# Selected-LSTM step reworked: output-gate products split into their own PSUM bank, candidate gate packed beside the forget gate, per-quadrant completion counts, next guess prefetched

A Trainium2 kernel in raw Bass, reviewed for correctness before it was run.

## The reference

~~~python
import numpy as np
import jax
import jax.numpy as jnp
def _softmax(x, axis=-1):
    return jax.nn.softmax(x, axis=axis)
def _gelu(x):
    return jax.nn.gelu(x, approximate=True)
def _silu(x):
    return jax.nn.silu(x)
def _sigmoid(x):
    return jax.nn.sigmoid(x)
def _layernorm(x, axis=-1, eps=1e-05):
    m = jnp.mean(x, axis=axis, keepdims=True)
    v = jnp.var(x, axis=axis, keepdims=True)
    return (x - m) / jnp.sqrt(v + eps)
def _scatter_add(tgt, idx, src, axis=0):
    return tgt.at[idx].add(src)
def _segment_sum(src, seg, n):
    return jax.ops.segment_sum(src, seg, n)
kernel_name = 'mk_gnn_ffn_d1_gnn_r8_6375b1'
def setup_inputs(seed: int=0):
    np.random.seed(seed)
    _w = jnp.asarray
    def _rec_inputs():
        import jax
        import jax.numpy as jnp
        _gk = jax.random.key(seed)
        x = 7.22e-05 + 1 * jax.random.normal(jax.random.fold_in(_gk, 1), (1250, 512), jnp.float32)
        _s = jax.random.randint(jax.random.fold_in(_gk, 2), (10000,), 0, 1250, jnp.int32)
        _d = jax.random.randint(jax.random.fold_in(_gk, 3), (10000,), 0, 1250, jnp.int32)
        _loop = jnp.arange(1250, dtype=jnp.int32)
        src = jnp.concatenate([_s, _d, _loop])
        dst = jnp.concatenate([_d, _s, _loop])
        _o = jnp.argsort(dst, stable=True)
        src = src[_o]
        dst = dst[_o]
        edge_weight = jax.random.uniform(jax.random.fold_in(_gk, 12), (21250,), jnp.float32, 0.0, 0.999994)
        return (x, src, dst, edge_weight)
    x, src, dst, edge_weight = _rec_inputs()
    def _L0_gnn_setup():
        import jax, jax.numpy as jnp
        import numpy as np
        N = 2048
        D = 512
        NNZ = 20480
        NUM_ITERS = 10
        key = jax.random.key(seed)
        k1, k2, k3, k4 = jax.random.split(key, 4)
        x = jax.random.normal(k1, (N, D), dtype=jnp.float32)
        edge_val = jax.random.uniform(k2, (NNZ,), dtype=jnp.float32)
        edge_row = jnp.sort(jax.random.randint(k3, (NNZ,), 0, N, dtype=jnp.int32))
        edge_col = jax.random.randint(k4, (NNZ,), 0, N, dtype=jnp.int32)
        alpha = jnp.zeros((1,), dtype=jnp.float32)
        beta = jnp.zeros((1,), dtype=jnp.float32)
        sigma = jnp.ones((1,), dtype=jnp.float32)
        return {'x': x, 'alpha': alpha, 'beta': beta, 'sigma': sigma, 'edge_val': edge_val, 'edge_row': edge_row, 'edge_col': edge_col, 'num_iters': NUM_ITERS}
    _L0_gnn_all = _L0_gnn_setup()
    _L0_gnn_in = {k: v for k, v in _L0_gnn_all.items() if k in ('alpha', 'beta', 'sigma')}
    del _L0_gnn_all
    def _L0_ffn_setup():
        import jax, jax.numpy as jnp
        import numpy as np
        B, T, I, H, S = (64, 128, 512, 512, 4)
        def _lstm_activate(gates, c):
            i, f, g, o = jnp.split(gates, 4, axis=-1)
            c_new = jax.nn.sigmoid(f) * c + jax.nn.sigmoid(i) * jnp.tanh(g)
            h_new = jax.nn.sigmoid(o) * jnp.tanh(c_new)
            return (h_new, c_new)
        key = jax.random.key(seed)
        ks = jax.random.split(key, 7)
        sc_i = 1.0 / np.sqrt(I)
        sc_h = 1.0 / np.sqrt(H)
        x = jax.random.normal(ks[0], (B, T, I), jnp.float32)
        W_ih = jax.random.normal(ks[1], (S, 4 * H, I), jnp.float32) * sc_i
        W_hh = jax.random.normal(ks[2], (S, 4 * H, H), jnp.float32) * sc_h
        b_ih = jax.random.normal(ks[3], (S, 4 * H), jnp.float32) * sc_h
        b_hh = jax.random.normal(ks[4], (S, 4 * H), jnp.float32) * sc_h
        W_sel = jax.random.normal(ks[5], (S, 2 * H + I), jnp.float32) * sc_h
        b_sel = jax.random.normal(ks[6], (S,), jnp.float32) * sc_h
        return {'x': x, 'W_ih': W_ih, 'W_hh': W_hh, 'b_ih': b_ih, 'b_hh': b_hh, 'W_sel': W_sel, 'b_sel': b_sel}
    _L0_ffn_all = _L0_ffn_setup()
    _L0_ffn_in = {k: v for k, v in _L0_ffn_all.items() if k in ('W_ih', 'W_hh', 'b_ih', 'b_hh', 'W_sel', 'b_sel')}
    del _L0_ffn_all
    return {'x': x, 'src': src, 'dst': dst, 'edge_weight': edge_weight, 'L0_gnn_alpha': _L0_gnn_in['alpha'], 'L0_gnn_beta': _L0_gnn_in['beta'], 'L0_gnn_sigma': _L0_gnn_in['sigma'], 'L0_ffn_W_ih': _L0_ffn_in['W_ih'], 'L0_ffn_W_hh': _L0_ffn_in['W_hh'], 'L0_ffn_b_ih': _L0_ffn_in['b_ih'], 'L0_ffn_b_hh': _L0_ffn_in['b_hh'], 'L0_ffn_W_sel': _L0_ffn_in['W_sel'], 'L0_ffn_b_sel': _L0_ffn_in['b_sel']}
def reference(x, src, dst, edge_weight, L0_gnn_alpha, L0_gnn_beta, L0_gnn_sigma, L0_ffn_W_ih, L0_ffn_W_hh, L0_ffn_b_ih, L0_ffn_b_hh, L0_ffn_W_sel, L0_ffn_b_sel):
    import jax
    import jax.numpy as jnp
    def _L0_gnn_ref(x, alpha, beta, sigma, edge_val, edge_row, edge_col, num_iters):
        import jax, jax.numpy as jnp
        import numpy as np
        N = 2048
        D = 512
        NNZ = 20480
        NUM_ITERS = 10
        n = x.shape[0]
        xn = x * jax.lax.rsqrt(jnp.maximum(jnp.sum(x * x, axis=1, keepdims=True), 1e-12))
        sim_e = jnp.sum(xn[edge_row] * xn[edge_col], axis=-1)
        sim_e = jnp.where(edge_row == edge_col, 0.0, sim_e)
        s = jnp.exp(sigma[0])
        sigma_sq = 2.0 * s * s
        sim_e = jnp.exp(sim_e / (2.0 * sigma_sq))
        sup = edge_val * sim_e
        normalize = jax.ops.segment_sum(sup, edge_row, num_segments=n)
        a = jnp.exp(alpha[0])
        b = jnp.exp(beta[0])
        denom = b + normalize[:, None] * a + a
        def step(out, _):
            Ax = jax.ops.segment_sum(sup[:, None] * out[edge_col], edge_row, num_segments=n)
            out = (x * b + (Ax + out) * a) / denom
            return (out, None)
        out, _ = jax.lax.scan(step, x, None, length=num_iters)
        return out
    def _L0_ffn_ref(x, W_ih, W_hh, b_ih, b_hh, W_sel, b_sel):
        import jax, jax.numpy as jnp
        import numpy as np
        B, T, I, H, S = (64, 128, 512, 512, 4)
        def _lstm_activate(gates, c):
            i, f, g, o = jnp.split(gates, 4, axis=-1)
            c_new = jax.nn.sigmoid(f) * c + jax.nn.sigmoid(i) * jnp.tanh(g)
            h_new = jax.nn.sigmoid(o) * jnp.tanh(c_new)
            return (h_new, c_new)
        Bx, Tx, Ix = x.shape
        Sx, fourH, _ = W_ih.shape
        Hx = fourH // 4
        c0 = jnp.zeros((Bx, Hx), x.dtype)
        g0 = x[:, 0] @ W_ih[0].T + b_ih[0] + b_hh[0]
        h, c = _lstm_activate(g0, c0)
        def step(carry, x_t):
            h, c = carry
            sel_in = jnp.concatenate([h, c, x_t], axis=-1)
            logits = sel_in @ W_sel.T + b_sel
            onehot = jax.nn.one_hot(jnp.argmax(logits, axis=-1), Sx, dtype=x_t.dtype)
            g_all = jnp.einsum('bi,sgi->bsg', x_t, W_ih) + jnp.einsum('bh,sgh->bsg', h, W_hh) + b_ih + b_hh
            g = jnp.einsum('bsg,bs->bg', g_all, onehot)
            h2, c2 = _lstm_activate(g, c)
            return ((h2, c2), h2)
        xs = jnp.swapaxes(x[:, 1:], 0, 1)
        (_, _), hs = jax.lax.scan(step, (h, c), xs)
        outputs = jnp.concatenate([h[:, None], jnp.swapaxes(hs, 0, 1)], axis=1)
        return outputs
    x = x + _L0_gnn_ref(_layernorm(x, axis=-1), L0_gnn_alpha, L0_gnn_beta, L0_gnn_sigma, edge_weight, src, dst, 10)
    x = x + _L0_ffn_ref(_layernorm(x, axis=-1)[None], L0_ffn_W_ih, L0_ffn_W_hh, L0_ffn_b_ih, L0_ffn_b_hh, L0_ffn_W_sel, L0_ffn_b_sel)[0]
    return x
_drawn_inputs = setup_inputs
def setup_inputs(seed=0):
    import zlib
    import numpy as np
    out = dict(_drawn_inputs(seed))
    spreads = {}
    factors = {}
    for name, (base, spread) in spreads.items():
        noise = np.random.default_rng([zlib.crc32(name.encode()), seed]).standard_normal(out[name].shape)
        drawn = base * np.exp(spread * noise) if base else spread * noise
        out[name] = jnp.asarray(drawn.astype(out[name].dtype))
    for name, factor in factors.items():
        out[name] = (out[name] * factor).astype(out[name].dtype)
    return out
~~~

## The kernel before

This version passed the check below.

Parts that the change does not touch are left out, as marked.

~~~python
import concourse.bass as bass
from concourse import mybir
from contextlib import ExitStack
def gnn_then_selected_lstm(
    nc: bass.Bass,
    x: bass.AP,
    src_main: bass.AP,
    src_tail: bass.AP,
    dst_main: bass.AP,
    dst_tail: bass.AP,
    ew_main: bass.AP,
    ew_tail: bass.AP,
    scalars: bass.AP,
    w_ih: bass.AP,
    w_hh: bass.AP,
    b_ih: bass.AP,
    b_hh: bass.AP,
    w_sel_state: bass.AP,
    w_sel_x: bass.AP,
    out: bass.AP,
):
    f32, f16, i32, u32 = mybir.dt.float32, mybir.dt.float16, mybir.dt.int32, mybir.dt.uint32
    ALU, ACT, AX = mybir.AluOpType, mybir.ActivationFunctionType, mybir.AxisListType
    P = 128
    N, D = x.shape
    RT = -(-N // P)
    NP = RT * P
    LAST = N - (RT - 1) * P
    KC = D // P
    S = w_sel_x.shape[2]
    G = 4
    SUB = D // P
    EC = src_main.shape[1]
    ET = src_tail.shape[0]
    NQ = 4
    ECP = -(-(EC + 1) // NQ) * NQ
    NN = NP * NP
    CW = NN // P + 1
    ITERS = 10
    COLS = [(c, min(512, NP - c)) for c in range(0, NP, 512)]
    TB = 250
    SG = S * G
    CHUNKS = (N // TB - 1) * SG
    TG = 25
    NBLK = N // TG
    EPS = 1e-5
    WARM = 5
    A, B = 11, 13
    MS, OS = 15, 11
    GATE_SCALE = float(2 ** (A + B + 1))
    WB = 4
    WIT = S * KC * 2 // WB
    adj = [nc.dram_tensor(f"adjacency_{b}", (P * CW,), f32, kind="Internal").ap() for b in range(2)]
    gx_dram = nc.dram_tensor("gate_inputs", (SG, P, N, SUB), f32, kind="Internal").ap()
    lx_dram = nc.dram_tensor("logit_inputs", (NP, S), f32, kind="Internal").ap()
    pick_dram = nc.dram_tensor("guessed_sets", (NP,), i32, kind="Internal").ap()
    x1_dram = nc.dram_tensor("x1_rows", (NP, D), f32, kind="Internal").ap()
    ctx = ExitStack()
    with ctx:
        def sb(name, shape, dt, where=ctx):
            return where.enter_context(nc.sbuf_tensor(name, shape, dt))
        def sem(name):
            return ctx.enter_context(nc.semaphore(name))
# ... lines 64 to 85 left out
        with ExitStack() as graph:
            X = sb("X", [P, RT, D], f32, graph)
# ... lines 88 to 116 left out
        adj_words = Adj[:, :, :].rearrange("p t n -> p (t n)")
        XB = adj_words[:, 0:RT * D].rearrange("p (t d) -> p t d", t=RT)
        T = adj_words[:, RT * D:2 * RT * D].rearrange("p (t d) -> p t d", t=RT)
        inv_b = sim[:, 0, :]
        WH = sb("WH", [P, S * KC, 2, 4, D], f16)
        with ExitStack() as project:
            wst = sb("wst", [P, WB, 2, D], f32, project)
            wih = sb("wih", [P, G, KC, D], f32, project)
            gstage = sb("gstage", [P, 2, TB, SUB], f32, project)
        gateT = sb("gateT", [P, G * SUB, 33], f32)
        gates = sb("gates", [P, G * SUB], f32)
        acts = sb("acts", [P, G * SUB + SUB], f32)
        cprod = sb("cprod", [P, 2 * SUB], f32)
        osig = sb("osig", [P, SUB], f32)
        tanc = sb("tanc", [P, SUB], f32)
        hfull = sb("hfull", [P, SUB], f32)
        hparts = sb("hparts", [P, SUB, 17], f16)
        lx_now = sb("lx_now", [P, S], f32)
        owsel = sb("owsel", [P, SUB, S], f32)
        wselT = sb("wselT", [P, 2 * SUB, S], f32)
        lmax = sb("lmax", [1, 1], f32)
        lmark = sb("lmark", [1, S], f32)
        pick = sb("pick", [1, 1], i32)
        hist = xT
        gblk = sb("gblk", [P, 2, SG, TG, SUB], f32)
        wih_next = sb("wih_next", [P, SUB, KC, P], f32)
        gx_next = sb("gx_next", [P, 2, TB, SUB], f32)
        lx_row = sb("lx_row", [1, NP, S], f32)
        pick_row = sb("pick_row", [1, NP], i32)
        x1_t = wih_next[:, 0:2, :, :].rearrange("p b k n -> p b (k n)")
        out_t = wih_next[:, 2:4, :, :].rearrange("p b k n -> p b (k n)")
        ps = ctx.enter_context(nc.psum_tensor("ps", [P, 8, 512], f32))
        gate_ps = ps[:, 0, :]
        logit_ps = ps[0:1, 1, 0:S]
        seal_ps = ps[0:1, 2, 0:1]
        unit_ps = ps[:, 3, 0:TB]
        x_in = sem("x_in")
        square_ready = sem("square_ready")
        root_ready = sem("root_ready")
        edges_in = sem("edges_in")
        adj_zeroed = sem("adj_zeroed")
        places_free = [sem(f"places_free{b}") for b in range(NQ)]
        small_in = sem("small_in")
        zero_set = sem("zero_set")
# ... lines 161 to 216 left out
        owsel_ready = sem("owsel_ready")
        lx_set = sem("lx_set")
        logits_mm = sem("logits_mm")
        lmax_ready = sem("lmax_ready")
        lmark_ready = sem("lmark_ready")
        pick_ready = sem("pick_ready")
        scatter_seen = sem("scatter_seen")
        stage_seen = sem("stage_seen")
        pick_seen = sem("pick_seen")
        gates_mm = sem("gates_mm")
        turned = sem("turned")
        gx_set = sem("gx_set")
        gates_ready = sem("gates_ready")
        acts_ready = sem("acts_ready")
        cprod_ready = sem("cprod_ready")
        osig_ready = sem("osig_ready")
        c_ready = sem("c_ready")
        tanc_ready = sem("tanc_ready")
        h_full = sem("h_full")
# ... lines 236 to 239 left out
        EIT = ECP // NQ
        NCH = len(COLS)
        TQ = [(q, min(4, RT - q)) for q in range(0, RT, 4)]
        NTQ = KC * len(TQ)
        block = ctx.enter_context(nc.Block())
        @block.sync
        def _(sp):
# ... lines 247 to 260 left out
            sp.dma_start(lx_dram.rearrange("(t p) s -> p t s", p=P), lx_t[:, :, :]).then_inc(lx_out, 16)
            sp.dma_start(pick_dram.rearrange("(t p) -> p t", p=P), pick_t[:, :], allow_slow_non_contiguous=True).then_inc(lx_out, 16)
            sp.wait_ge(x1_out, 16)
            sp.wait_ge(graph_free, 1)
# ... lines 265 to 275 left out
            with sp.Fori(0, S - 1) as s:
                for g in range(G):
                    sp.wait_ge(proj_mm, sp.snap(s * (G * SUB) + (g + 1) * SUB))
                    sp.dma_start(wih[:, g, :, :].rearrange("p k n -> p (k n)"),
                                 w_ih[:, bass.ds(s + 1, 1), g, :].rearrange("p a n -> p (a n)")).then_inc(wih_in[g], 16)
                    store(s, g)
            for g in range(G):
# ... lines 283 to 287 left out
            sp.dma_start(lx_row[0:1, :, :], lx_dram.rearrange("(a t) s -> a t s", a=1)).then_inc(rows_in, 16)
            sp.dma_start(pick_row[0:1, :], pick_dram.rearrange("(a t) -> a t", a=1)).then_inc(rows_in, 16)
            for b in range(2):
                sp.dma_start(gblk[:, b, :, :, :].rearrange("p s t c -> p s (t c)"),
# ... lines 292 to 297 left out
            def store_chunk(c):
                sp.wait_ge(unit_out, sp.snap(c * SUB + (SUB + 1)))
                sp.wait_ge(gx_stored, sp.snap(c * 16 + 16 * (SG + 2)))
                sp.dma_start(gx_dram[bass.ds(c % SG, 1), :, bass.ds((c // SG) * TB + TB, TB), :].rearrange("a p t c -> p (a t c)"),
                             gx_next[:, bass.ds(c % 2, 1), :, :].rearrange("p a t c -> p (a t c)")).then_inc(gx_stored, 16)
            for u in range(SUB):
                load_unit(sp.snap(0), u)
# ... lines 305 to 324 left out
        def _(pool):
# ... lines 326 to 339 left out
            def scatter(q, n):
# ... lines 341 to 343 left out
                pool.indirect_dma_start(
                    out=adj[q % 2].rearrange("(n a) -> n a", a=1),
                    out_offset=bass.IndirectOffsetOnAxis(ap=where_[:, q, :], axis=0),
                    in_=total[:, q, :], in_offset=None, compute_op=ALU.add,
                    bounds_check=last_word, oob_is_err=True).then_inc(scattered[q % 2], 16)
            def landed(q, n16):
                pool.wait_ge(scattered[q % 2], n16)
# ... lines 351 to 372 left out
            for r in range(RT):
                pool.wait_ge(m_high, r + 1)
                pool.tensor_tensor(M_parts[:, 1, r, :], Adj[:, r, :], M_parts[:, 0, r, :], ALU.subtract).then_inc(m_low, 1)
            def low_part(new, r, n):
                pool.wait_ge(t_high, n)
                pool.tensor_tensor(new[:, 1, r, :], T[:, r, :], new[:, 0, r, :], ALU.subtract).then_inc(t_low, 1)
            for r in range(RT):
                low_part(O_parts[1], r, r + 1)
# ... lines 381 to 386 left out
            with pool.Fori(0, WIT) as i:
                n = pool.snap(i + 1)
                for b in range(WB):
# ... lines 390 to 392 left out
                    pool.tensor_tensor(WH[:, chunk, 1, j:j + 2, :].rearrange("p a j n -> p (a j n)"),
                                       wst[:, b, :, :].rearrange("p j n -> p (j n)"),
                                       WH[:, chunk, 0, j:j + 2, :].rearrange("p a j n -> p (a j n)"),
                                       ALU.subtract).then_inc(whh_low[b], 1)
            pool.wait_ge(rows_in, 32)
            pool.wait_ge(lx_ready, 2)
            pool.tensor_copy(lx_now[0:1, :], lx_row[0:1, 0, :]).then_inc(lx_set, 1)
            def side_steps(t, n, n2):
                pool.wait_ge(logits_mm, n)
                pool.tensor_copy(lx_now[0:1, :], lx_row[0:1, bass.ds(t + 1, 1), :].rearrange("a t s -> a (t s)")).then_inc(lx_set, 1)
                pool.wait_ge(h_full, n2)
                pool.tensor_copy(hist[:, :, bass.ds(t, 1)].rearrange("p s t -> p (s t)"), hfull[:, :]).then_inc(hist_free, 1)
            with pool.Fori(0, N) as t:
                side_steps(t, pool.snap(t + 1), pool.snap(t * 2 + 2))
        @block.scalar
        def _(act):
# ... lines 409 to 416 left out
            act.dma_start(wselx[:, :, :], w_sel_x).then_inc(small_in, 16)
            act.dma_start(wsel[:, :, :], w_sel_state).then_inc(small_in, 16)
            act.wait_ge(edge_ready, 1)
            for tile, main, tail in ((src_i, src_main, src_tail), (dst_i, dst_main, dst_tail), (ew, ew_main, ew_tail)):
# ... lines 421 to 423 left out
            act.activation(ab[:, 0:2], scal_b[:, 0:2], ACT.Exp).then_inc(ab_ready, 1)
            act.activation(ab[:, 2:3], scal_b[:, 2:3], ACT.Exp, scale=-2.0).then_inc(ab_ready, 1)
            def take_root(n):
                act.wait_ge(square_ready, n)
                act.activation(root[:, :], square[:, :], ACT.Sqrt).then_inc(root_ready, 1)
            take_root(1)
            take_root(2)
            def evacuate_transposes(first):
                for k in range(KC):
                    for q, (r0, m) in enumerate(TQ):
                        i = first + k * len(TQ) + q
                        act.wait_ge(trans_mm, i + 1)
                        act.activation(xT[:, k, r0 * P:(r0 + m) * P], ps[:, i % 8, 0:m * P], ACT.Copy).then_inc(trans_out, 1)
            evacuate_transposes(0)
            act.wait_ge(ab_ready, 3)
            for r in range(RT):
                for c, (c0, m) in enumerate(COLS):
# ... lines 441 to 445 left out
                    act.activation(sim[:, r % 2, c0:c0 + m], ps[:, 2 + 3 * (r % 2) + c, 0:m], ACT.Exp,
                                   scale=ab[:, 3:4]).then_inc(sim_exp, 1)
            for r in range(RT):
                act.wait_ge(m_ready, r + 1)
# ... lines 450 to 464 left out
            def load_half(i, b):
                act.wait_ge(whh_low[b], act.snap(i + 1))
                act.dma_start(wst[:, b, :, :].rearrange("p j n -> p (j n)"),
                              w_v[:, bass.ds(i * (WB // 2) + b // 2, 1), b % 2, :].rearrange("p a n -> p (a n)")).then_inc(whh_in[b], 16)
            def split_halves(i, more):
                for b in range(WB):
# ... lines 471 to 475 left out
                    act.wait_ge(whh_in[b], act.snap(i * 16 + 16))
                    act.activation(wst[:, b, :, 0:3 * P], wst[:, b, :, 0:3 * P], ACT.Copy, scale=float(2 ** (A - 1))).then_inc(whh_scaled[b], 1)
                    act.activation(wst[:, b, :, 3 * P:D], wst[:, b, :, 3 * P:D], ACT.Copy, scale=float(2 ** A)).then_inc(whh_scaled[b], 1)
                    act.wait_ge(whh_scaled[b], act.snap(i * 2 + 2))
                    act.activation(WH[:, bass.ds(i * (WB // 2) + b // 2, 1), 0, j:j + 2, :].rearrange("p a j n -> p (a j n)"),
# ... lines 481 to 485 left out
            split_halves(act.snap(WIT - 1), False)
            act.activation(root[:, :], square[:, :], ACT.Tanh)
            def act_block(i, b, stored):
                act.wait_ge(gblk_in[b], act.snap(i * 16 + 16))
                with act.Fori(0, TG) as tl:
                    n = act.snap(i * (2 * TG) + tl + (b * TG + 1))
                    act.wait_ge(pick_ready, n)
                    act.sem_inc(pick_seen, 1)
                    r = act.value_load(pick[0:1, 0:1], min_val=1, max_val=S)
                    act.activation(gateT[:, :, 32:33].rearrange("p (g c) a -> p g (c a)", g=G),
                                   gblk[:, b, bass.ds(r * G - G, G), bass.ds(tl, 1), :].rearrange("p s t c -> p s (t c)"),
                                   ACT.Copy).then_inc(gx_set, 1)
                    act.wait_ge(gates_ready, n)
                    act.activation(acts[:, 0:G * SUB], gates[:, :], ACT.Tanh, scale=1.0 / GATE_SCALE).then_inc(acts_ready, 1)
                    act.wait_ge(c_ready, act.snap(i * (2 * TG) + tl + (b * TG + 2)))
                    act.activation(tanc[:, :], acts[:, G * SUB:G * SUB + SUB], ACT.Tanh, scale=0.5).then_inc(tanc_ready, 1)
                if stored is not None:
                    act.wait_ge(gx_set, act.snap(i * (2 * TG) + (b + 1) * TG))
                    act.wait_ge(gx_stored, stored)
                    act.dma_start(gblk[:, b, :, :, :].rearrange("p s t c -> p s (t c)"),
                                  gx_dram[:, :, bass.ds(i * (2 * TG) + (b + 2) * TG, TG), :].rearrange("s p t c -> p s (t c)")
                                  ).then_inc(gblk_in[b], 16)
            ahead = -(-CHUNKS * SUB // (2 * TG)) - 1
            with act.Fori(0, ahead) as i:
# ... lines 510 to 523 left out
        def _(dve):
# ... lines 525 to 538 left out
            dve.wait_ge(scal_mm, 1)
            dve.tensor_copy(scal_b[:, :], ps[:, 7, 0:3 + S]).then_inc(scal_mm, 1)
            dve.wait_ge(ab_ready, 2)
            dve.tensor_scalar(ab[:, 3:4], ab[:, 2:3], 0.25, None, ALU.mult).then_inc(ab_ready, 1)
            roots = [0]
            def inverse_root(to):
# ... lines 545 to 571 left out
            for r in range(RT):
                dve.tensor_scalar(O1[:, r, :], O0[:, r, :], sumsq[:, r:r + 1], None, ALU.mult).then_inc(xn_ready, 1)
            dve.wait_ge(masks, 4)
            link(dve.tensor_copy(dump_f[:, :], dump_i[:, :]))
# ... lines 576 to 585 left out
            with dve.Fori(0, EIT) as i:
# ... lines 587 to 589 left out
                for b in range(NQ):
                    dve.tensor_scalar(kdiag[:, b, :], ident[:, :], kcol[b], None, ALU.mult).then_inc(kd_ready[b], 1)
                for b in range(NQ):
                    dve.wait_ge(kr_ready[b], n)
                    dve.tensor_scalar(same[:, b, :], ps[:, 2 * b, 0:P], kcol[b], None, ALU.is_equal).then_inc(same_ready[b], 1)
                    dve.scalar_tensor_tensor(out=junk[:, b, :], in0=ps[:, 2 * b, 0:P], scalar=kcol[b], in1=below[:, :],
                                             op0=ALU.is_equal, op1=ALU.mult, accum_out=earlier[:, b:b + 1]).then_inc(earlier_ready[b], 1)
# ... lines 597 to 600 left out
                for b in range(NQ):
                    dve.wait_ge(shift_ready[b], n)
                    dve.wait_ge(places_free[b], n)
                    dve.tensor_tensor(where_[:, b, :], shift[:, b:b + 1], kcol[b], ALU.add).then_inc(places_ready[b], 1)
                    dve.wait_ge(total_mm[b], n)
                    dve.tensor_copy(total[:, b, :], ps[:, 2 * b + 1, 0:1]).then_inc(edge_out[b], 1)
            dve.wait_ge(adj_in, 32)
            for r in range(RT):
                dve.tensor_tensor(Adj[:, r, :], Adj[:, r, :], Adj1[:, r * NP:(r + 1) * NP], ALU.add).then_inc(adj_sum, 1)
            for r in range(RT):
                c = r // 4
# ... lines 612 to 629 left out
            for r in range(RT):
                link(dve.tensor_tensor(Adj[:, r, :], Adj[:, r, :], inv_b, ALU.mult))
                blk = Adj[:, r, r * P:(r + 1) * P]
                dve.scalar_tensor_tensor(out=blk, in0=ident[:, :], scalar=adn[:, r:r + 1], in1=blk,
                                         op0=ALU.mult, op1=ALU.add).then_inc(m_ready, 1)
            dve.wait_ge(m_low, RT)
            for r in range(RT):
                dve.tensor_scalar(T[:, r, :], O0[:, r, :], float(2 ** OS), None, ALU.mult).then_inc(t_ready, 1)
            for r in range(RT):
                link(dve.tensor_scalar(XB[:, r, :], O0[:, r, :], bdn[:, r:r + 1], None, ALU.mult))
            dve.sem_inc(prop_ready, 1)
            with dve.Fori(0, ITERS // 2) as i:
                for half in range(2):
                    for r in range(RT):
                        dve.wait_ge(prop_mm, dve.snap(i * (2 * RT) + (half * RT + r + 1)))
                        dve.scalar_tensor_tensor(out=T[:, r, :], in0=ps[:, r % 8, :], scalar=float(2.0 ** -MS), in1=XB[:, r, :],
                                                 op0=ALU.mult, op1=ALU.add).then_inc(t_ready, 1)
            dve.wait_ge(t_ready, (ITERS + 1) * RT)
            for r in range(RT):
# ... lines 649 to 653 left out
            for r in range(RT):
                dve.tensor_scalar(O1[:, r, :], X[:, r, :], mv[:, r, 0:1], rstd[:, r:r + 1], ALU.subtract, ALU.mult).then_inc(y_ready, 1)
            dve.wait_ge(small_in, 16 * 5)
            dve.wait_ge(lx_mm, 1)
# ... lines 658 to 661 left out
            link(dve.tensor_reduce(lx_m[:, :], lx_t[:, :, :], AX.X, ALU.max))
            link(dve.tensor_tensor(lx_w[:, :, :], lx_t[:, :, :], lx_m[:, :].rearrange("p (t a) -> p t a", a=1).broadcast_to([P, RT, S]), ALU.is_ge))
            link(dve.tensor_tensor(lx_w[:, :, :], lx_w[:, :, :], ramp[:, :].rearrange("p (a s) -> p a s", a=1).broadcast_to([P, RT, S]), ALU.mult))
            dve.tensor_reduce(pick_t[:, :], lx_w[:, :, :], AX.X, ALU.max).then_inc(lx_ready, 1)
            link(dve.tensor_tensor(biases[:, :], biases[:, :], bias2[:, :], ALU.add))
            bv = biases[:, :].rearrange("p (s g c) -> p s g c", s=S, g=G)
            link(dve.tensor_scalar(bv[:, :, 0:3, :], bv[:, :, 0:3, :], GATE_SCALE / 2, None, ALU.mult))
            link(dve.tensor_scalar(bv[:, :, 3:4, :], bv[:, :, 3:4, :], GATE_SCALE, None, ALU.mult))
            link(dve.tensor_scalar(wsel[:, :, 0:SUB], wsel[:, :, 0:SUB], 0.5, None, ALU.mult))
            link(dve.tensor_scalar(wsel[:, :, SUB:2 * SUB], wsel[:, :, SUB:2 * SUB], float(2.0 ** -(B + 1)), None, ALU.mult))
            gv = gscale[:, :].rearrange("p (s g c) -> p s g c", s=S, g=G)
            link(dve.memset(gv[:, :, 0:3, :], GATE_SCALE / 2))
            link(dve.memset(gv[:, :, 3:4, :], GATE_SCALE))
            dve.wait_ge(graph_free, 1)
            dve.wait_ge(x1_out, 16)
            dve.sem_inc(proj_out, 8)
            dve.sem_inc(gx_stored, 32)
            with dve.Fori(0, S) as s:
                for c in range(G * SUB):
# ... lines 681 to 683 left out
                    dve.tensor_scalar(gstage[:, c // SUB % 2, :, c % SUB], ps[:, c % 8, 0:TB], GATE_SCALE if c // SUB == 3 else GATE_SCALE / 2,
                                      biases[:, bass.ds(s * (G * SUB) + c, 1)], ALU.mult, ALU.add).then_inc(proj_out, 1)
            for b in range(WB):
                dve.wait_ge(whh_low[b], WIT + 1)
            dve.wait_ge(gx_stored, 16 * (SG + 2))
            dve.wait_ge(proj_mm, S * G * SUB)
            dve.wait_ge(proj_out, S * G * SUB + 8)
            link(dve.memset(gateT[:, :, :], 0.0))
            link(dve.memset(gate_ps, 0.0))
            link(dve.memset(acts[:, G * SUB:G * SUB + SUB], 0.0))
            link(dve.memset(lx_now[:, :], 0.0))
            dve.sem_inc(lx_ready, 1)
            link(dve.memset(tanc[:, :], 0.0))
            link(dve.memset(owsel[:, :, :], 0.0))
            link(dve.tensor_copy(wselT[:, :, :], wsel[:, :, :].rearrange("p s c -> p c s")))
            dve.memset(hparts[:, :, :], 0.0).then_inc(h_ready, 1)
            dve.sem_inc(hist_free, 1)
            dve.sem_inc(c_ready, 1)
            dve.sem_inc(owsel_ready, 1)
            dve.sem_inc(tanc_ready, 1)
            dve.sem_inc(lmark_ready, 1)
            def choose(n, n1):
                dve.wait_ge(logits_mm, n)
                dve.tensor_reduce(lmax[:, :], logit_ps, AX.X, ALU.max).then_inc(lmax_ready, 1)
                dve.wait_ge(lmax_ready, n)
                dve.scalar_tensor_tensor(out=lmark[:, :], in0=logit_ps, scalar=lmax[:, 0:1], in1=ramp[0:1, :],
                                         op0=ALU.is_ge, op1=ALU.mult).then_inc(lmark_ready, 1)
                dve.wait_ge(lmark_ready, n1)
                dve.tensor_reduce(pick[:, :], lmark[:, :], AX.X, ALU.max).then_inc(pick_ready, 1)
            def cell(t, n, n2):
                dve.wait_ge(gates_mm, n)
                dve.transpose(gateT[:, :, 0:32], gate_ps.rearrange("p (c q) -> p c q", q=32)).then_inc(turned, 1)
                dve.wait_ge(turned, n)
                dve.wait_ge(gx_set, n)
                dve.tensor_reduce(gates[:, :], gateT[:, :, 0:33:16], AX.X, ALU.add).then_inc(gates_ready, 1)
                dve.wait_ge(acts_ready, n)
                dve.scalar_tensor_tensor(out=cprod[:, :], in0=acts[:, 0:2 * SUB], scalar=1.0, in1=acts[:, 3 * SUB:5 * SUB],
                                         op0=ALU.add, op1=ALU.mult).then_inc(cprod_ready, 1)
                dve.tensor_scalar(osig[:, :], acts[:, 2 * SUB:3 * SUB], 1.0, float(2 ** B), ALU.add, ALU.mult).then_inc(osig_ready, 1)
                dve.wait_ge(cprod_ready, n)
                dve.scalar_tensor_tensor(out=acts[:, 4 * SUB:5 * SUB], in0=cprod[:, SUB:2 * SUB], scalar=0.5, in1=cprod[:, 0:SUB],
                                         op0=ALU.mult, op1=ALU.add).then_inc(c_ready, 1)
                dve.wait_ge(osig_ready, n)
                dve.wait_ge(hist_free, n)
                dve.tensor_tensor(owsel[:, :, :], osig[:, :].rearrange("p (c a) -> p c a", a=1).broadcast_to([P, SUB, S]),
                                  wselT[:, SUB:2 * SUB, :], ALU.mult).then_inc(owsel_ready, 1)
                dve.wait_ge(tanc_ready, dve.snap(t + 2))
                dve.tensor_tensor(hfull[:, :], osig[:, :], tanc[:, :], ALU.mult).then_inc(h_full, 1)
                dve.tensor_tensor(hparts[:, :, 0], osig[:, :], tanc[:, :], ALU.mult).then_inc(h_full, 1)
                dve.wait_ge(h_full, n2)
                dve.tensor_tensor(hparts[:, :, 16], hfull[:, :], hparts[:, :, 0], ALU.subtract).then_inc(h_ready, 1)
            choose(1, 2)
            dve.sem_inc(unit_out, 1)
            def step(t):
                n = dve.snap(t + 1)
                cell(t, n, dve.snap(t * 2 + 2))
                choose(dve.snap(t + 2), dve.snap(t + 3))
                return n
            with dve.Fori(0, CHUNKS) as c:
                with dve.Fori(0, SUB) as u:
                    n = step(dve.snap(c * SUB + u))
                    column = dve.snap((c % SG) * SUB + u)
                    dve.wait_ge(gx_stored, dve.snap(c * 16 + 16 * (SG + 1)))
                    dve.wait_ge(unit_mm, n)
                    dve.tensor_scalar(gx_next[:, bass.ds(c % 2, 1), :, bass.ds(u, 1)].rearrange("p a t c -> p (a t c)"), unit_ps,
                                      gscale[:, bass.ds(column, 1)], biases[:, bass.ds(column, 1)],
                                      ALU.mult, ALU.add).then_inc(unit_out, 1)
            with dve.Fori(CHUNKS * SUB, N - 1) as t:
                step(t)
            cell(dve.snap(N - 1), N, 2 * N)
            for t in range(RT):
                b = t % 2
                rows = P if t < RT - 1 else LAST
                if t >= 2:
                    dve.wait_ge(out_done[b], 16 * (t // 2))
                dve.wait_ge(x1_back[b], 16 * (t // 2 + 1))
                dve.wait_ge(out_mm, t + 1)
                x1_v = x1_t[0:rows, b, :].rearrange("p (j s q) -> p s j q", j=4, s=SUB)
                out_v = out_t[0:rows, b, :].rearrange("p (j s q) -> p s j q", j=4, s=SUB)
                for s in range(SUB):
                    dve.scalar_tensor_tensor(out=out_v[:, s, :, :],
                                             in0=ps[0:rows, 2 + b, s * P:(s + 1) * P].rearrange("p (j q) -> p j q", j=4),
                                             scalar=float(2.0 ** -(B + 1)), in1=x1_v[:, s, :, :],
                                             op0=ALU.mult, op1=ALU.add).then_inc(out_sum, 1)
        @block.tensor
        def _(pe):
            pe.wait_ge(consts, 1)
            pe.wait_ge(small_in, 16 * 5)
            nc.tensor.matmul(ps[:, 7, 0:3 + S], ones[0:1, :], scal[0:1, :], start=True, stop=True).then_inc(scal_mm, 1)
            pe.wait_ge(masks, 4)
            pe.wait_ge(scal_mm, 2)
            def transposes(src, first, ready, want):
                for k in range(KC):
                    for q, (r0, m) in enumerate(TQ):
# ... lines 778 to 780 left out
                        for r in range(r0, r0 + m):
                            if k == 0:
                                pe.wait_ge(ready, r + 1)
                            last = nc.tensor.transpose(ps[:, i % 8, (r - r0) * P:(r - r0 + 1) * P],
                                                       src[:, r, k * P:(k + 1) * P], ident[:, :])
                        last.then_inc(trans_mm, 1)
            transposes(O1, 0, xn_ready, 0)
            pe.wait_ge(trans_out, NTQ)
            with pe.Fori(0, EIT) as i:
                n = pe.snap(i + 1)
                for b in range(NQ):
                    pe.wait_ge(kd_ready[b], n)
                    nc.tensor.matmul(ps[:, 2 * b, 0:P], ones[:, :], kdiag[:, b, :], start=True, stop=True).then_inc(kr_ready[b], 1)
                for b in range(NQ):
                    pe.wait_ge(same_ready[b], n)
                    nc.tensor.matmul(ps[:, 2 * b + 1, 0:1], same[:, b, :], ew[:, bass.ds(i * NQ + b, 1)],
                                     start=True, stop=True).then_inc(total_mm[b], 1)
            for q in range(NQ):
                pe.wait_ge(edge_out[q], EIT)
            for r in range(RT):
                for c, (c0, m) in enumerate(COLS):
                    if r >= 2:
                        pe.wait_ge(sim_exp, NCH * (r - 2) + c + 1)
                    for k in range(KC):
                        last = nc.tensor.matmul(ps[:, 2 + 3 * (r % 2) + c, 0:m], xT[:, k, r * P:(r + 1) * P],
                                                xT[:, k, c0:c0 + m], start=(k == 0), stop=(k == KC - 1))
                    last.then_inc(sim_mm, 1)
            pe.wait_ge(adj_ready, RT)
            for c, (c0, m) in enumerate(COLS):
                for r in range(RT):
                    last = nc.tensor.matmul(ps[:, c, 0:m], ones[:, :], Adj[:, r, c0:c0 + m], start=(r == 0), stop=(r == RT - 1))
            last.then_inc(deg_mm, 1)
            pe.wait_ge(prop_ready, 1)
            with pe.Fori(0, ITERS // 2) as i:
                for half in range(2):
                    old = O_parts[1 - half]
                    for r in range(RT):
                        pe.wait_ge(t_ready, pe.snap(i * (2 * RT) + (half * RT + r + RT - (1 if r < RT - 8 else 7))))
                        for c in range(RT):
                            if r == 0:
                                pe.wait_ge(t_low, pe.snap(i * (2 * RT) + (half * RT + c + 1)))
                            for m_part, o_part in ((0, 0), (0, 1), (1, 0)):
                                last = nc.tensor.matmul(ps[:, r % 8, :], M_parts[:, m_part, c, r * P:(r + 1) * P], old[:, o_part, c, :],
                                                        start=(c == 0 and m_part + o_part == 0), stop=(c == RT - 1 and m_part == 1))
                        last.then_inc(prop_mm, 1)
            transposes(O1, NTQ, y_ready, 0)
            pe.wait_ge(trans_out, 2 * NTQ)
            pe.sem_inc(graph_free, 1)
            for t in range(RT):
                for k in range(KC):
                    last = nc.tensor.matmul(ps[:, 0, t * S:(t + 1) * S], xT[:, k, t * P:(t + 1) * P], wselx[:, k, :],
                                            start=(k == 0), stop=(k == KC - 1))
            last.then_inc(lx_mm, 1)
            pe.wait_ge(lx_ready, 1)
            with pe.Fori(0, S) as s:
                n16 = pe.snap(s * 16 + 16)
                for g in range(G):
                    pe.wait_ge(wih_in[g], n16)
                    for u in range(SUB):
                        c = g * SUB + u
                        pe.wait_ge(proj_out, pe.snap(s * (G * SUB) + (c + 1)))
                        for k in range(KC):
                            last = nc.tensor.matmul(ps[:, c % 8, 0:TB], wih[:, g, k, u * P:(u + 1) * P],
                                                    xT[:, k, 0:TB], start=(k == 0), stop=(k == KC - 1))
                        last.then_inc(proj_mm, 1)
            for b in range(WB):
                pe.wait_ge(whh_low[b], WIT + 1)
            def logits(t, n):
                pe.wait_ge(lx_set, n)
                pe.wait_ge(lmark_ready, n)
                nc.tensor.matmul(logit_ps, ones[:, 0:1], lx_now[:, :], start=True, stop=False)
                pe.wait_ge(c_ready, n)
                for k in range(SUB):
                    nc.tensor.matmul(logit_ps, acts[:, G * SUB + k:G * SUB + k + 1], wselT[:, k, :], start=False, stop=False)
                pe.wait_ge(owsel_ready, n)
                pe.wait_ge(tanc_ready, n)
                for k in range(SUB):
                    last = nc.tensor.matmul(logit_ps, tanc[:, k:k + 1], owsel[:, k, :], start=False, stop=(k == SUB - 1))
                last.then_inc(logits_mm, 1)
            def products(s, n, first):
                if first:
                    pe.wait_ge(h_ready, n)
                for k in range(KC):
                    for part in range(2):
                        for j in range(4):
                            nc.tensor.matmul(gate_ps[32 * j:32 * j + 17, :], hparts[:, k, :], WH[:, s * KC + k, part, j, :],
                                             start=(k == 0 and part == 0), stop=(k == KC - 1 and part == 1),
                                             tile_position=(0, 32 * j))
            def products_of(chosen, n, first):
                with pe.If_lt(chosen, 3):
                    with pe.If_lt(chosen, 2):
                        products(3, n, first)
                    with pe.Else():
                        products(2, n, first)
                with pe.Else():
                    with pe.If_lt(chosen, 4):
                        products(1, n, first)
                    with pe.Else():
                        products(0, n, first)
            guess = pe.alloc_register("guess")
            chosen = pe.alloc_register("chosen")
            column = pe.alloc_register("column")
            pe.wait_ge(rows_in, 32)
            pe.sem_inc(pick_seen, 1)
            def step(t, n):
                pe.reg_load(guess, pick_row[0:1, bass.ds(t, 1)])
                logits(t, n)
                products_of(guess, n, True)
                pe.wait_ge(pick_ready, n)
                pe.sem_inc(pick_seen, 1)
                pe.reg_load(chosen, pick[0:1, 0:1])
                with pe.If_ne(chosen, guess):
                    products_of(chosen, n, False)
                nc.tensor.matmul(seal_ps, hparts[:, 0, 0:1], hparts[:, 0, 0:1], start=True, stop=True).then_inc(gates_mm, 1)
            def unit(c, u, n, w_in):
                pe.wait_ge(wih_next_in, w_in)
                pe.wait_ge(unit_out, n)
                for k in range(KC):
                    last = nc.tensor.matmul(unit_ps, wih_next[:, u, k, :], xT[:, k, bass.ds((c // SG) * TB + TB, TB)],
                                            start=(k == 0), stop=(k == KC - 1))
                last.then_inc(unit_mm, 1)
            with pe.Fori(0, CHUNKS) as c:
                with pe.Fori(0, SUB) as u:
# ... lines 904 to 918 left out
            with pe.Fori(CHUNKS * SUB, N) as t:
                step(t, pe.snap(t + 1))
                for _ in range(WARM):
                    nc.tensor.matmul(ps[:, 2, :], WH[:, 0, 0, 0, 0:P], WH[:, 0, 0, 0, :], start=True, stop=True)
            pe.wait_ge(hist_free, N + 1)
            for t in range(RT):
                rows = P if t < RT - 1 else LAST
                if t >= 2:
                    pe.wait_ge(out_sum, SUB * (t - 1))
                for s in range(SUB):
                    last = nc.tensor.transpose(ps[0:rows, 2 + t % 2, s * P:(s + 1) * P], hist[:, s, t * P:t * P + rows], ident[:, :])
                last.then_inc(out_mm, 1)
def kernel(**inputs):
    import numpy as np
# ... lines 933 to 936 left out
    P, D, S = 128, get["x"].shape[1], get["L0_ffn_W_ih"].shape[0]
# ... lines 938 to 968 left out
    for name, a in arrays.items():
        a = np.ascontiguousarray(a)
        given[f"in_{name}"] = a
        args.append(nc.dram_tensor(f"in_{name}", a.shape, mb.dt.from_np(a.dtype), kind="ExternalInput").ap())
    out = nc.dram_tensor("out_rows", get["x"].shape, mb.dt.from_np(get["x"].dtype), kind="ExternalOutput").ap()
# ... lines 974 to 977 left out
~~~

## The change

The change shortens the serial path of each LSTM step. The recurrent products for i, f and g are computed first into 256 columns of one PSUM bank. There g shares the f columns on neighbouring rows, by means of a stationary operand shifted by one column. The o gate goes to a second bank, so the cell update can start while TensorE is still computing it. The seal matmul is replaced by four increments per group of products, and the guessed set for the next step is loaded into a register ahead of time.

~~~diff
--- before.py
+++ after.py
@@ -122,16 +122,18 @@
         with ExitStack() as project:
             wst = sb("wst", [P, WB, 2, D], f32, project)
             wih = sb("wih", [P, G, KC, D], f32, project)
             gstage = sb("gstage", [P, 2, TB, SUB], f32, project)
-        gateT = sb("gateT", [P, G * SUB, 33], f32)
+        gateT = sb("gateT", [P, 2 * SUB, 48], f32)
+        osum = sb("osum", [P, 2, SUB], f32)
+        otan = sb("otan", [P, SUB], f32)
         gates = sb("gates", [P, G * SUB], f32)
         acts = sb("acts", [P, G * SUB + SUB], f32)
         cprod = sb("cprod", [P, 2 * SUB], f32)
         osig = sb("osig", [P, SUB], f32)
         tanc = sb("tanc", [P, SUB], f32)
         hfull = sb("hfull", [P, SUB], f32)
-        hparts = sb("hparts", [P, SUB, 17], f16)
+        hparts = sb("hparts", [P, SUB, 19], f16)
         lx_now = sb("lx_now", [P, S], f32)
         owsel = sb("owsel", [P, SUB, S], f32)
         wselT = sb("wselT", [P, 2 * SUB, S], f32)
         lmax = sb("lmax", [1, 1], f32)
@@ -142,14 +144,15 @@
         wih_next = sb("wih_next", [P, SUB, KC, P], f32)
         gx_next = sb("gx_next", [P, 2, TB, SUB], f32)
         lx_row = sb("lx_row", [1, NP, S], f32)
         pick_row = sb("pick_row", [1, NP], i32)
+        turned_terms = gateT[:, :, :].rearrange("p b (x r) -> p r b x", r=16)[:, 0:2, :, :]
         x1_t = wih_next[:, 0:2, :, :].rearrange("p b k n -> p b (k n)")
         out_t = wih_next[:, 2:4, :, :].rearrange("p b k n -> p b (k n)")
         ps = ctx.enter_context(nc.psum_tensor("ps", [P, 8, 512], f32))
-        gate_ps = ps[:, 0, :]
+        gate_ps = ps[:, 0, 0:2 * P]
+        ogate_ps = ps[:, 4, 0:P]
         logit_ps = ps[0:1, 1, 0:S]
-        seal_ps = ps[0:1, 2, 0:1]
         unit_ps = ps[:, 3, 0:TB]
         x_in = sem("x_in")
         square_ready = sem("square_ready")
         root_ready = sem("root_ready")
@@ -222,9 +225,14 @@
         pick_ready = sem("pick_ready")
         scatter_seen = sem("scatter_seen")
         stage_seen = sem("stage_seen")
         pick_seen = sem("pick_seen")
-        gates_mm = sem("gates_mm")
+        guess_mm = sem("guess_mm")
+        settled = sem("settled")
+        ogate_mm = sem("ogate_mm")
+        oturned = sem("oturned")
+        osum_ready = sem("osum_ready")
+        otan_ready = sem("otan_ready")
         turned = sem("turned")
         gx_set = sem("gx_set")
         gates_ready = sem("gates_ready")
         acts_ready = sem("acts_ready")
@@ -491,13 +499,15 @@
                     n = act.snap(i * (2 * TG) + tl + (b * TG + 1))
                     act.wait_ge(pick_ready, n)
                     act.sem_inc(pick_seen, 1)
                     r = act.value_load(pick[0:1, 0:1], min_val=1, max_val=S)
-                    act.activation(gateT[:, :, 32:33].rearrange("p (g c) a -> p g (c a)", g=G),
-                                   gblk[:, b, bass.ds(r * G - G, G), bass.ds(tl, 1), :].rearrange("p s t c -> p s (t c)"),
+                    act.activation(turned_terms[:, :, :, 2].rearrange("p r (y c) -> p r y c", y=2),
+                                   gblk[:, b, bass.ds(r * G - G, G), bass.ds(tl, 1), :].rearrange("p (r y) t c -> p r y (t c)", r=2),
                                    ACT.Copy).then_inc(gx_set, 1)
                     act.wait_ge(gates_ready, n)
                     act.activation(acts[:, 0:G * SUB], gates[:, :], ACT.Tanh, scale=1.0 / GATE_SCALE).then_inc(acts_ready, 1)
+                    act.wait_ge(osum_ready, n)
+                    act.activation(otan[:, :], osum[:, 1, :], ACT.Tanh, scale=1.0 / GATE_SCALE).then_inc(otan_ready, 1)
                     act.wait_ge(c_ready, act.snap(i * (2 * TG) + tl + (b * TG + 2)))
                     act.activation(tanc[:, :], acts[:, G * SUB:G * SUB + SUB], ACT.Tanh, scale=0.5).then_inc(tanc_ready, 1)
                 if stored is not None:
                     act.wait_ge(gx_set, act.snap(i * (2 * TG) + (b + 1) * TG))
@@ -667,9 +677,9 @@
             bv = biases[:, :].rearrange("p (s g c) -> p s g c", s=S, g=G)
             link(dve.tensor_scalar(bv[:, :, 0:3, :], bv[:, :, 0:3, :], GATE_SCALE / 2, None, ALU.mult))
             link(dve.tensor_scalar(bv[:, :, 3:4, :], bv[:, :, 3:4, :], GATE_SCALE, None, ALU.mult))
             link(dve.tensor_scalar(wsel[:, :, 0:SUB], wsel[:, :, 0:SUB], 0.5, None, ALU.mult))
-            link(dve.tensor_scalar(wsel[:, :, SUB:2 * SUB], wsel[:, :, SUB:2 * SUB], float(2.0 ** -(B + 1)), None, ALU.mult))
+            link(dve.tensor_scalar(wsel[:, :, SUB:2 * SUB], wsel[:, :, SUB:2 * SUB], 0.5, None, ALU.mult))
             gv = gscale[:, :].rearrange("p (s g c) -> p s g c", s=S, g=G)
             link(dve.memset(gv[:, :, 0:3, :], GATE_SCALE / 2))
             link(dve.memset(gv[:, :, 3:4, :], GATE_SCALE))
             dve.wait_ge(graph_free, 1)
@@ -689,8 +699,9 @@
             dve.wait_ge(proj_mm, S * G * SUB)
             dve.wait_ge(proj_out, S * G * SUB + 8)
             link(dve.memset(gateT[:, :, :], 0.0))
             link(dve.memset(gate_ps, 0.0))
+            link(dve.memset(ogate_ps, 0.0))
             link(dve.memset(acts[:, G * SUB:G * SUB + SUB], 0.0))
             link(dve.memset(lx_now[:, :], 0.0))
             dve.sem_inc(lx_ready, 1)
             link(dve.memset(tanc[:, :], 0.0))
@@ -709,35 +720,43 @@
                 dve.scalar_tensor_tensor(out=lmark[:, :], in0=logit_ps, scalar=lmax[:, 0:1], in1=ramp[0:1, :],
                                          op0=ALU.is_ge, op1=ALU.mult).then_inc(lmark_ready, 1)
                 dve.wait_ge(lmark_ready, n1)
                 dve.tensor_reduce(pick[:, :], lmark[:, :], AX.X, ALU.max).then_inc(pick_ready, 1)
-            def cell(t, n, n2):
-                dve.wait_ge(gates_mm, n)
+            def cell(t, n, n2, n4):
+                dve.wait_ge(guess_mm, n4)
+                dve.wait_ge(settled, n4)
                 dve.transpose(gateT[:, :, 0:32], gate_ps.rearrange("p (c q) -> p c q", q=32)).then_inc(turned, 1)
+                dve.wait_ge(gx_set, n)
                 dve.wait_ge(turned, n)
-                dve.wait_ge(gx_set, n)
-                dve.tensor_reduce(gates[:, :], gateT[:, :, 0:33:16], AX.X, ALU.add).then_inc(gates_ready, 1)
+                dve.tensor_reduce(gates[:, :].rearrange("p (r b) -> p r b", r=2), turned_terms, AX.X, ALU.add).then_inc(gates_ready, 1)
+                dve.wait_ge(ogate_mm, n4)
+                dve.tensor_reduce(osum[:, 0, :], ogate_ps.rearrange("p (c q) -> p c q", q=32), AX.X, ALU.add,
+                                  apply_transpose=True).then_inc(oturned, 1)
+                dve.wait_ge(gates_ready, n)
+                dve.wait_ge(oturned, n)
+                dve.tensor_tensor(osum[:, 1, :], osum[:, 0, :], gates[:, 2 * SUB:3 * SUB], ALU.add).then_inc(osum_ready, 1)
                 dve.wait_ge(acts_ready, n)
                 dve.scalar_tensor_tensor(out=cprod[:, :], in0=acts[:, 0:2 * SUB], scalar=1.0, in1=acts[:, 3 * SUB:5 * SUB],
                                          op0=ALU.add, op1=ALU.mult).then_inc(cprod_ready, 1)
-                dve.tensor_scalar(osig[:, :], acts[:, 2 * SUB:3 * SUB], 1.0, float(2 ** B), ALU.add, ALU.mult).then_inc(osig_ready, 1)
                 dve.wait_ge(cprod_ready, n)
                 dve.scalar_tensor_tensor(out=acts[:, 4 * SUB:5 * SUB], in0=cprod[:, SUB:2 * SUB], scalar=0.5, in1=cprod[:, 0:SUB],
                                          op0=ALU.mult, op1=ALU.add).then_inc(c_ready, 1)
+                dve.wait_ge(hist_free, n)
+                dve.wait_ge(otan_ready, n)
+                dve.scalar_tensor_tensor(out=owsel[:, :, :], in0=otan[:, :].rearrange("p (c a) -> p c a", a=1).broadcast_to([P, SUB, S]),
+                                         scalar=1.0, in1=wselT[:, SUB:2 * SUB, :], op0=ALU.add, op1=ALU.mult).then_inc(owsel_ready, 1)
+                dve.tensor_scalar(osig[:, :], otan[:, :], 1.0, float(2 ** B), ALU.add, ALU.mult).then_inc(osig_ready, 1)
                 dve.wait_ge(osig_ready, n)
-                dve.wait_ge(hist_free, n)
-                dve.tensor_tensor(owsel[:, :, :], osig[:, :].rearrange("p (c a) -> p c a", a=1).broadcast_to([P, SUB, S]),
-                                  wselT[:, SUB:2 * SUB, :], ALU.mult).then_inc(owsel_ready, 1)
                 dve.wait_ge(tanc_ready, dve.snap(t + 2))
                 dve.tensor_tensor(hfull[:, :], osig[:, :], tanc[:, :], ALU.mult).then_inc(h_full, 1)
-                dve.tensor_tensor(hparts[:, :, 0], osig[:, :], tanc[:, :], ALU.mult).then_inc(h_full, 1)
+                dve.tensor_tensor(hparts[:, :, 1], osig[:, :], tanc[:, :], ALU.mult).then_inc(h_full, 1)
                 dve.wait_ge(h_full, n2)
-                dve.tensor_tensor(hparts[:, :, 16], hfull[:, :], hparts[:, :, 0], ALU.subtract).then_inc(h_ready, 1)
+                dve.tensor_tensor(hparts[:, :, 17], hfull[:, :], hparts[:, :, 1], ALU.subtract).then_inc(h_ready, 1)
             choose(1, 2)
             dve.sem_inc(unit_out, 1)
             def step(t):
                 n = dve.snap(t + 1)
-                cell(t, n, dve.snap(t * 2 + 2))
+                cell(t, n, dve.snap(t * 2 + 2), dve.snap(t * 4 + 4))
                 choose(dve.snap(t + 2), dve.snap(t + 3))
                 return n
             with dve.Fori(0, CHUNKS) as c:
                 with dve.Fori(0, SUB) as u:
@@ -749,9 +768,9 @@
                                       gscale[:, bass.ds(column, 1)], biases[:, bass.ds(column, 1)],
                                       ALU.mult, ALU.add).then_inc(unit_out, 1)
             with dve.Fori(CHUNKS * SUB, N - 1) as t:
                 step(t)
-            cell(dve.snap(N - 1), N, 2 * N)
+            cell(dve.snap(N - 1), N, 2 * N, 4 * N)
             for t in range(RT):
                 b = t % 2
                 rows = P if t < RT - 1 else LAST
                 if t >= 2:
@@ -844,55 +863,78 @@
                                                     xT[:, k, 0:TB], start=(k == 0), stop=(k == KC - 1))
                         last.then_inc(proj_mm, 1)
             for b in range(WB):
                 pe.wait_ge(whh_low[b], WIT + 1)
-            def logits(t, n):
+            def logits(n):
                 pe.wait_ge(lx_set, n)
                 pe.wait_ge(lmark_ready, n)
                 nc.tensor.matmul(logit_ps, ones[:, 0:1], lx_now[:, :], start=True, stop=False)
-                pe.wait_ge(c_ready, n)
+                pe.wait_ge(owsel_ready, n)
                 for k in range(SUB):
                     nc.tensor.matmul(logit_ps, acts[:, G * SUB + k:G * SUB + k + 1], wselT[:, k, :], start=False, stop=False)
-                pe.wait_ge(owsel_ready, n)
                 pe.wait_ge(tanc_ready, n)
                 for k in range(SUB):
                     last = nc.tensor.matmul(logit_ps, tanc[:, k:k + 1], owsel[:, k, :], start=False, stop=(k == SUB - 1))
                 last.then_inc(logits_mm, 1)
-            def products(s, n, first):
-                if first:
-                    pe.wait_ge(h_ready, n)
+            def cell_products(s, done):
                 for k in range(KC):
                     for part in range(2):
                         for j in range(4):
-                            nc.tensor.matmul(gate_ps[32 * j:32 * j + 17, :], hparts[:, k, :], WH[:, s * KC + k, part, j, :],
-                                             start=(k == 0 and part == 0), stop=(k == KC - 1 and part == 1),
-                                             tile_position=(0, 32 * j))
-            def products_of(chosen, n, first):
-                with pe.If_lt(chosen, 3):
-                    with pe.If_lt(chosen, 2):
-                        products(3, n, first)
+                            nc.tensor.matmul(gate_ps[32 * j:32 * j + 18, :], hparts[:, k, 1:19], WH[:, s * KC + k, part, j, 0:2 * P],
+                                             start=(k == 0 and part == 0), stop=False, tile_position=(0, 32 * j))
+                        for j in range(4):
+                            last = nc.tensor.matmul(gate_ps[32 * j:32 * j + 18, P:2 * P], hparts[:, k, 0:18],
+                                                    WH[:, s * KC + k, part, j, 3 * P:4 * P],
+                                                    start=False, stop=(k == KC - 1 and part == 1), tile_position=(0, 32 * j))
+                            if k == KC - 1 and part == 1:
+                                last.then_inc(done, 1)
+            def output_products(s):
+                for k in range(KC):
+                    for part in range(2):
+                        for j in range(4):
+                            last = nc.tensor.matmul(ogate_ps[32 * j:32 * j + 18, :], hparts[:, k, 1:19],
+                                                    WH[:, s * KC + k, part, j, 2 * P:3 * P],
+                                                    start=(k == 0 and part == 0), stop=(k == KC - 1 and part == 1),
+                                                    tile_position=(0, 32 * j))
+                            if k == KC - 1 and part == 1:
+                                last.then_inc(ogate_mm, 1)
+            def of_set(value, work):
+                with pe.If_lt(value, 3):
+                    with pe.If_lt(value, 2):
+                        work(3)
                     with pe.Else():
-                        products(2, n, first)
+                        work(2)
                 with pe.Else():
-                    with pe.If_lt(chosen, 4):
-                        products(1, n, first)
+                    with pe.If_lt(value, 4):
+                        work(1)
                     with pe.Else():
-                        products(0, n, first)
+                        work(0)
             guess = pe.alloc_register("guess")
+            guess_next = pe.alloc_register("guess_next")
             chosen = pe.alloc_register("chosen")
             column = pe.alloc_register("column")
             pe.wait_ge(rows_in, 32)
             pe.sem_inc(pick_seen, 1)
+            pe.reg_load(guess_next, pick_row[0:1, 0:1])
             def step(t, n):
-                pe.reg_load(guess, pick_row[0:1, bass.ds(t, 1)])
-                logits(t, n)
-                products_of(guess, n, True)
-                pe.wait_ge(pick_ready, n)
-                pe.sem_inc(pick_seen, 1)
-                pe.reg_load(chosen, pick[0:1, 0:1])
+                pe.reg_mov(guess, guess_next)
+                def guessed(s):
+                    logits(n)
+                    pe.wait_ge(h_ready, n)
+                    cell_products(s, guess_mm)
+                    pe.reg_load(guess_next, pick_row[0:1, bass.ds(t + 1, 1)])
+                    pe.wait_ge(pick_ready, n)
+                    pe.sem_inc(pick_seen, 1)
+                    pe.reg_load(chosen, pick[0:1, 0:1])
+                    with pe.If_eq(chosen, S - s):
+                        pe.sem_inc(settled, 4)
+                        output_products(s)
+                def repeated(s):
+                    cell_products(s, settled)
+                    output_products(s)
+                of_set(guess, guessed)
                 with pe.If_ne(chosen, guess):
-                    products_of(chosen, n, False)
-                nc.tensor.matmul(seal_ps, hparts[:, 0, 0:1], hparts[:, 0, 0:1], start=True, stop=True).then_inc(gates_mm, 1)
+                    of_set(chosen, repeated)
             def unit(c, u, n, w_in):
                 pe.wait_ge(wih_next_in, w_in)
                 pe.wait_ge(unit_out, n)
                 for k in range(KC):
~~~

## The check

The check is the build for the chip, then a run in the instruction-level simulator with its race detector on. The run must end, and the outputs must be finite and agree with the reference within bounds. The ways it can end:

A. it passes
B. a data race: two accesses to the same memory (SBUF, PSUM or DRAM) that nothing orders, a PSUM bank conflict among them
C. a semaphore race: a wait that different increments can meet, or an increment or clear that is not ordered with a wait and can change what the wait sees
D. deadlock or hang: instructions wait on each other for ever, whether the build finds the cycle, the simulator stops, or the run times out
E. NaN or inf turns up in an output or on the way
F. wrong values: finite, but they differ from the reference by more than the check allows
G. a read of memory that was never written or still holds another tile's data, or an access out of bounds
H. the build refuses the kernel: no space, an operand or instruction that the hardware rules do not allow, or a check of the builder such as low-precision accumulation
I. the chip stops the program with an error

## The review, before the run

**Row packing.** `hparts` is 19 wide, with the high part at 1, the low part at 17 and zeros elsewhere from the full memset. Slice `1:19` puts high and low on rows 0 and 16 of each quadrant; slice `0:18` puts them on rows 1 and 17. In columns `P:2*P`, row 0 is therefore f plus 0 and row 1 is 0 plus g. In columns `0:P`, row 1 is 0, so `gates[:, 2*SUB:3*SUB]` is only the input term of o.

`turned_terms` selects 16x+r, that is {0,16,32} and {1,17,33}. The ScalarE write maps gate 2r+y to i, f, o, g, which matches `acts`.

**Written bits.** Each quadrant's `start=True` matmul writes 18 rows by 256 columns. The g matmul then accumulates on the same 18 rows inside those columns. The Trainium skill's PSUM page clears bits per bank and quadrant, so the four j groups do not disturb one another. Rows 18–31 stay zero from the memsets of `gate_ps` and `ogate_ps`. Columns `0:P` never see `stop=True` themselves. That page says the flag has no hardware effect, but a strict per-element group check would object.

**Counts.**
- `guess_mm` gets 4 per step.
- `settled` gets 4, either from `pe.sem_inc(settled, 4)` or from the repeated products.
- `ogate_mm` gets 4 from exactly one path, because `If_eq(chosen, S - s)` and `If_ne(chosen, guess)` are complementary while guesses lie in 1..4.
- Waits use 4t+4, and 4N for the last cell.
- An early `settled` is harmless because `guess_mm` is waited on as well.
- Step t+1 cannot increment `settled` before VectorE passes step t's wait, since it needs the next `pick_ready`.

**Deadlock.** `logits` and `choose` need no gate products. The o products need nothing from VectorE beyond `h_ready` and `pick_ready`. ScalarE's order (acts, otan, tanc) matches VectorE's order (gates, osum, c, owsel). No cycle found.

**Reuse.**
- `hparts` is rewritten after all three product semaphores.
- `gate_ps` and `ogate_ps` are rewritten only after `h_ready`, which follows the waits on `turned` and `oturned`.
- `osum` is protected by `otan_ready`.
- `otan` is protected by the wait on `osig_ready` and by owsel → `logits_mm` → `choose`.
- `hfull` is still protected by `hist_free`.
- `pick` is loaded into `chosen` before anything raises `settled`.
- Bank 4 has no other user once all projections are drained. Transposing bank 0 while TensorE writes bank 4 is no collision.

**Dropped wait.** `logits` no longer waits on `c_ready`; it reads c after `owsel_ready`. The owsel instruction follows the c instruction on VectorE, and no wait between them depends on c. This rests on in-order completion of one engine. The kernel already relies on that for TensorE, with `last.then_inc(proj_mm, 1)` covering earlier matmuls, and the skill calls the VectorE queue strict FIFO. Probably accepted.

**Bounds and space.** `pick_row[... t + 1]` reaches 1250 of 1280 and the last value is unused. `gateT` shrinks by 576 bytes per partition and the additions are about 64. The later buffers shift down about 512 bytes and still overlay the same released regions.

**Numerics.** owsel is now (otan+1)·w·0.5, equal to the old form up to exact powers of two. The o scaling stays 2^(A+B) = GATE_SCALE/2. Summation order is nearly unchanged, so selected sets should not flip.

**Least trusted place.** `tensor_reduce(..., apply_transpose=True)` on fp32 PSUM is new here. It must transpose each 32×32 block and then sum 32 values into `[P, 4]`. With that meaning, row 0 plus row 16 plus zeros is right, and the shapes fit. The VectorE page places a 32×32 transpose unit in front of the datapath, and the existing fp32 `dve.transpose` from PSUM works. Another meaning or a dtype restriction would give H or F.

A 0.63, B 0.08, C 0.03, D 0.03, E 0.01, F 0.07, G 0.02, H 0.12, I 0.01

Forecast: A.

## The result

The version passed the check. It also gave the right result on a Trainium2 chip.

## Why

**Two gates in one block of columns.** `memset(hparts[:, :, :], 0.0)` clears all 19 columns. After that only columns 1 and 17 are written. With `hparts[:, k, 1:19]` the two parts of h land on rows 0 and 16 of a quadrant; with `hparts[:, k, 0:18]` they land on rows 1 and 17. In columns `P:2*P`, f therefore adds zero to g's rows and g adds zero to f's rows. `turned_terms` then sums rows {0,16} plus input slot 32, and rows {1,17} plus slot 33. ScalarE fills those slots with gate 2r+y, so the result order is i, f, o, g, as `acts` expects. Either slice put in place of the other would have moved both parts to rows that `turned_terms` reads for another gate.

**Accumulation.** Within a quadrant, the `start=(k == 0 and part == 0)` matmul covers 18 rows and 256 columns before the first g matmul touches it. The g matmul has `start=False` and stays inside that area. A `start=True` on g would have cleared the quadrant's bits for i and f as well, and their first partial sums would have been overwritten. When the guess is wrong, `repeated` begins with `start=True` again, so the rejected products are discarded.

**The o gate.** `tensor_reduce(..., apply_transpose=True)` sums all 32 rows of each quadrant, so the rows that the matmuls do not write must be zero. `memset(ogate_ps, 0.0)` provides that. Without it, rows 18–31 of bank 4 would still hold projection results. They are finite, so no NaN would show that they entered the sum. The pass and the chip result show that the new operand form does what the kernel needs.

**Counts with early increments.** `pe.sem_inc(settled, 4)` is attached to no matmul, so it is no sign that the products have finished. The completion signal on the correct-guess path is `last.then_inc(done, 1)` on `guess_mm`, four per step, and VectorE waits for both semaphores at 4t+4. On the wrong-guess path, `settled` is raised by the repeated matmuls themselves. `ogate_mm` gets four from exactly one of the two paths.

**Prefetched guess.** `guess_next` is a separate register. Had `guess` been reloaded in place, `If_ne(chosen, guess)` would have compared against the next row. A step could then run both paths or neither, and the counts would drift or stall.

**The dropped `c_ready` wait.** TensorE reads c in `acts` after `owsel_ready`. On VectorE the c instruction comes before the owsel instruction, and the waits between them, `hist_free` and `otan_ready`, do not depend on c. The order rests on VectorE finishing its instructions in order. The race detector accepted this. An owsel instruction placed above the c instruction would have let TensorE read the previous c.

**Reuse.** `hparts` is rewritten only after `guess_mm`, `settled` and `ogate_mm`. The next products wait on `h_ready`, which VectorE raises after it has waited on `turned` and `oturned`, so neither PSUM bank is overwritten before it is read. `otan` is protected because VectorE must pass `osig_ready` and the next `logits_mm` before the next `osum_ready`.

**Not settled.** None of the slips described above was run. No run leaves a single wait or memset out, so which of them the result depends on is known from reading alone. How often a guess was wrong, and so how often `repeated` ran, is not shown.

## On a chip

A simulator pass leaves open whether silicon keeps the c write ahead of `owsel_ready` with no wait on c between the two VectorE instructions; the Trainium skill's VectorE page reports stale reads between adjacent unwaited instructions, though of a different form from this one. This version did give the right result on a Trainium2 chip, which shows no failure there but, being one reported result, does not prove that the timing always holds.

## The review in hindsight

The forecast was right. The deciding steps were the row count for the two `hparts` slices, the four increments per path against waits at 4t+4, and the remark that "An early `settled` is harmless because `guess_mm` is waited on as well". Each was closed by a line of code.

Three suspicions were left open. The missing `c_ready` wait was marked "Probably accepted", and it was accepted. `apply_transpose=True` was named as the least trusted place; no line shown could settle its meaning, and the run did. The worry that columns `0:P` never see `stop=True` also came to nothing. The review states that rows 18–31 are zero but does not say that only the o path depends on it for its value, since it sums all 32 rows. That is a small gap and changed nothing.

## What to carry to other kernels

When a speculative path signals with a bare semaphore increment and no wait or drain before it covers the matmuls, check that the consumer also waits on increments attached to the matmuls themselves, and that every branch gives the same total per trip. When two results share PSUM columns on neighbouring rows, write out which row each stationary column reaches, and check that only the first matmul in that bank and quadrant starts the group and that the first one to write each shared column writes every row the later ones add to there. When a sum reads a whole 32-row block, make sure the rows that no matmul writes have been zeroed.
